# A change to a kernel

A Trainium2 kernel in raw Bass. Each change is traced through the code before it is run; then its result is given, and at the end why.

## The inputs

The reference program's inputs, by name, type and shape:

~~~text
x: float32 [8, 512, 256]
ctx_768: float32 [8, 1024, 192]
L0_xattn_w_q: float32 [256, 1024]
L0_xattn_w_kv: float32 [192, 2048]
L0_xattn_w_out: float32 [1024, 256]
L0_xattn_b_out: float32 [256]
L0_ffn_Wr: float32 [256, 8]
L0_ffn_br: float32 [8]
L0_ffn_W1: float32 [8, 256, 256]
L0_ffn_b1: float32 [8, 256]
L0_ffn_W2: float32 [8, 256, 256]
L0_ffn_b2: float32 [8, 256]
L1_xattn_q_w: float32 [256, 256]
L1_xattn_q_b: float32 [256]
L1_xattn_k_w: float32 [256, 192]
L1_xattn_k_b: float32 [256]
L1_xattn_v_w: float32 [256, 192]
L1_xattn_v_b: float32 [256]
L1_xattn_o_w: float32 [256, 256]
L1_xattn_o_b: float32 [256]
L1_ffn_W_in: float32 [256, 1024]
L1_ffn_b_in: float32 [1024]
L1_ffn_W_out: float32 [1024, 256]
L1_ffn_b_out: float32 [256]
~~~

## The kernel

This version passes the check below. Parts that the changes do not touch are left out, as marked.

~~~python
from contextlib import ExitStack
import concourse.bass as bass
from concourse import mybir
F32 = mybir.dt.float32
F32R = mybir.dt.float32r
I32 = mybir.dt.int32
U32 = mybir.dt.uint32
ALU = mybir.AluOpType
ACT = mybir.ActivationFunctionType
AX = mybir.AxisListType
P = 128
B, NQ, D = 8, 512, 256
NK, DC = 1024, 192
DC1 = DC - P
QT = NQ // P
KT = NK // P
DCH = D // P
EPS = 1e-5
H0, HD0 = 16, 64
NP = H0 // 2
SCALE0 = HD0 ** -0.5
# ... lines 22 to 25 left out
H1, HD1 = 16, 16
NG, GH = 4, 4
QD = 32
JQ = D // HD1
SCALE1 = HD1 ** -0.5
# ... lines 31 to 36 left out
class Pair:
    def __init__(self, b, p, half, parity):
        self.g = b * NP + p
        self.p = p
        self.set = parity
# ... lines 42 to 47 left out
    for qt in range(QT):
# ... lines 49 to 51 left out
    for qt in range(QT):
# ... lines 53 to 57 left out
    for qt in range(QT):
        nc.vector.tensor_scalar(xn[:, qt, :], xb[qt], mv[:, qt, 0:1], rstd[:, qt:qt + 1],
                                ALU.subtract, ALU.mult).then_inc(s_done, 1)
# ... lines 61 to 67 stand in the diff
        def psum(name, shape):
            return ctx.enter_context(nc.psum_tensor("a0_" + name, shape, F32))
        def sem(name):
            return ctx.enter_context(nc.semaphore("a0_" + name))
# ... lines 72 to 77 left out
        wv = sb("wv", [P, 4, H0 * HD0], F32R)
# ... lines 79 to 88 left out
        v_all = sb("v_all", [P, KT, H0 * HD0])
# ... lines 90 to 97 left out
        recip = sb("recip", [P, NQ])
        oT = sb("oT", [P, NP, NQ])
        kh_n = sb("kh_n", [P, NK], F32R)
        kl_n = sb("kl_n", [P, NK], F32R)
# ... lines 102 to 114 stand in the diff
        s_ws = sem("wk_parts_stored")
        s_ch = sem("ctx_high")
# ... lines 117 to 120 left out
        s_xs = sem("x_stored")
# ... lines 122 to 137 left out
        s_zero = sem("zero_fills")
        s_mx = sem("max_scores")
        s_max = sem("max_taken")
        s_mcol = sem("max_of_halves")
        s_mrow = sem("max_rows")
# ... lines 143 to 151 left out
        s_ot = sem("oT_ready")
        s_out = sem("out_projected")
# ... lines 154 to 160 stand in the diff
        pieces_k = k_hh[:].rearrange("p u h k -> p (u h) k")
        def split_tasks():
            for raw, out in ((raw_v, wv), (raw_k, pieces_k)):
                yield raw[:, 0, :], out[:, 0, :], None, out[:, 1, :]
                yield raw[0:DC1, 1, :], out[0:DC1, 2, :], out[DC1:P, 2, :], out[0:DC1, 3, :]
        block = ctx.enter_context(nc.Block())
        @block.sync
        def _(sp):
# ... lines 169 to 175 stand in the diff
                             ).then_inc(s_w[u], 16)
                sp.dma_start(wk[:, u, :, :].bitcast(F32),
                             wk_parts[bass.ds(col, 1), :, :, :].rearrange("a p c n -> p (a c) n")
# ... lines 179 to 182 left out
            def load_values(nx):
                sp.wait_ge(s_pv, KT * nx.g)
                sp.dma_start(v_pair[:, nx.set], v_all[:, :, bass.ds(nx.p * P, P)]).then_inc(s_vp[nx.set], 16)
            def stack(nx):
                u = nx.set
                heads = (slice(0, HD0), slice(HD0, P))
# ... lines 189 to 195 left out
                for hd in range(2):
                    move(q_hl[heads[0], u, hd, :], qz[heads[hd], hd, :])
                    move(q_hm[heads[0], u, hd, :], qz[heads[hd], hd, :])
# ... lines 199 to 204 left out
            def load_context(b):
                sp.dma_start(ctx_raw[:, 0, :], d["ctxT"][bass.ds(b, 1), 0:P, :].rearrange("a k n -> k (a n)")
                             ).then_inc(s_ctx, 16)
                sp.dma_start(ctx_raw[0:DC1, 1, :],
                             d["ctxT"][bass.ds(b, 1), P:DC, :].rearrange("a k n -> k (a n)")
                             ).then_inc(s_ctx, 16)
            def store(b):
                sp.wait_ge(s_x, QT * (b + 1))
                sp.dma_start(x_out[:, bass.ds(b * QT, QT), :], x_res[:]).then_inc(s_xs, 16)
            def batch(b, first, last):
# ... lines 215 to 218 left out
                for c, part in enumerate((ctx_high, ctx_low, ctx_tail)):
                    sp.dma_start(ctx_parts[bass.ds(b, 1), :, c, :].rearrange("a p k -> p (a k)"),
                                 part[:].bitcast(F32)).then_inc(s_cs, 16)
                sp.wait_ge(s_va, KT // 2 * (b + 1))
                sp.wait_ge(s_vd, KT // 2 * (b + 1))
                sp.dma_start(v_pair[:, 0], v_all[:, :, 0:P]).then_inc(s_vp[0], 16)
                load_weights(pair(b, 1))
                load_values(pair(b, 1))
                if not first:
                    store(b - 1)
                    sp.wait_ge(s_xs, 16 * b)
# ... lines 230 to 251 left out
            sp.dma_start(raw_v[:, 0, :], d["wv"][0:P, :]).then_inc(s_raw, 16)
            sp.dma_start(raw_v[0:DC1, 1, :], d["wv"][P:DC, :]).then_inc(s_raw, 16)
            sp.dma_start(raw_k[:, 0, :].rearrange("p (a n) -> p a n", a=NP),
                         d["wk"][:, 0:P, :].rearrange("a k n -> k a n")).then_inc(s_raw, 16)
            sp.dma_start(raw_k[0:DC1, 1, :].rearrange("p (a n) -> p a n", a=NP),
# ... lines 257 to 261 left out
            sp.wait_ge(s_zero, ZEROS)
            for c in range(4):
                sp.dma_start(wk_parts[:, :, c, :].rearrange("a p n -> p a n"),
                             pieces_k[:, c, :].bitcast(F32).rearrange("p (a n) -> p a n", a=NP)
# ... lines 266 to 274 left out
            sp.wait_ge(s_xs, 16 * B)
            sp.wait_ge(s_cs, 48 * B)
        @block.tensor
        def _(pe):
            def turn_queries(b):
                pe.wait_ge(s_ln, 14 * (b + 1))
                for c in range(DCH):
                    for qt in range(QT):
                        mm = pe.transpose(ps_m[:, c, qt * P:(qt + 1) * P], xn[:, qt, c * P:(c + 1) * P],
                                          ident[:])
                mm.then_inc(s_tr, 1)
            def project_k(pr):
                pe.wait_ge(s_w[pr.set], 32 * pr.loads)
                u = pr.set
# ... lines 289 to 294 left out
            def project_q(pr, before):
                u = pr.set
                if before is not None:
                    pe.wait_ge(s_rec, before.g + 1)
                pe.matmul(ps_x[:], wq[:, u, 0, :], xnT[:, 0, :], start=True, stop=False)
                pe.matmul(ps_x[:], wq[:, u, 1, :], xnT[:, 1, :], start=False, stop=True).then_inc(s_kq, 1)
            def max_scores(pr, c):
# ... lines 302 to 306 left out
                    pe.wait_ge(s_max, MS * pr.g + c - 1)
                pe.matmul(ps_m[:, n, :], qz[:, hd, qt * P:(qt + 1) * P],
# ... lines 309 to 318 stand in the diff
                keys = slice(t * P, (t + 1) * P)
                if t == 0:
# ... lines 321 to 328 left out
                for hd in range(2):
                    if t == 0:
                        pe.wait_ge(s_mkept, 2 * pr.g + 1 + hd)
                    mm = pe.matmul(ps_t[t % 2][:, hd, :], k_lm[0:HD0 + 2, u, hd, keys],
                                   q_hm[0:HD0 + 2, u, hd, :], start=False, stop=True)
                mm.then_inc(s_qk, 1)
            def probs_v(pr, t):
                pe.wait_ge(s_exp, KT * pr.g + t + 1)
                for hd in range(2):
                    mm = pe.matmul(ps_o[hd * HD0:(hd + 1) * HD0, :],
                                   v_pair[:, pr.set, t, hd * HD0:(hd + 1) * HD0], prob[:, t % RING, hd, :],
                                   start=(t == 0), stop=(t == KT - 1))
                mm.then_inc(s_pv, 1)
            def denominators(pr):
                pe.wait_ge(s_acc, (KT - 1) * (pr.g + 2))
                for hd in range(2):
                    mm = pe.matmul(ps_x[hd * HD0:(hd + 1) * HD0, :], ones[:, 0:HD0],
                                   prob_sum[:, hd, :], start=True, stop=True)
                mm.then_inc(s_den, 1)
            def attend(pr, before, nx, turned=None):
# ... lines 349 to 369 left out
                pe.wait_ge(s_vp[pr.set], 16 * pr.loads)
# ... lines 371 to 388 left out
            def project_v(b, t):
                if t >= 2:
                    pe.wait_ge(s_va if t % 2 == 0 else s_vd, KT // 2 * b + t // 2)
                for n in range(2):
                    cols = slice(n * 512, (n + 1) * 512)
                    for context, piece, rows in ctx_weights:
                        mm = pe.matmul(ps_t[t % 2][:, n, :], context[:, t * P:(t + 1) * P], wv[0:rows, piece, cols],
# ... lines 396 to 405 left out
            def batch(b, last):
# ... lines 407 to 422 left out
                        project_v(b + 1, t)
# ... lines 424 to 430 stand in the diff
            pe.wait_ge(s_wl, 2)
# ... lines 432 to 446 left out
        def _(act):
# ... lines 448 to 453 left out
            def split_high_k(nx):
                act.wait_ge(s_kq, 3 * nx.g + 2)
                nc.scalar.copy(kh_n[:], ps_m[:].rearrange("p a n -> p (a n)")).then_inc(s_hi, 1)
            def split_high_q(nx):
                act.wait_ge(s_kq, 3 * nx.g + 3)
                for hd in range(2):
                    rows = slice(hd * HD0, (hd + 1) * HD0)
                    nc.scalar.copy(qz[rows, hd, :], ps_x[rows, :]).then_inc(s_hi, 1)
            def keep_max_rows(nx):
                act.wait_ge(s_mrow, nx.g + 1)
                for hd in range(2):
                    nc.scalar.copy(q_hm[HD0:HD0 + 2, nx.set, hd, :], ps_x[HD0:HD0 + 2, :]).then_inc(s_mkept, 1)
            def keep_o(pr):
                act.wait_ge(s_pv, KT * (pr.g + 2))
                act.wait_ge(s_ot, pr.g)
                nc.scalar.copy(o_raw[:], ps_o[:]).then_inc(s_oraw, 1)
            def split_context_high(b, c):
# ... lines 471 to 473 left out
                else:
                    out, whole = ctx_tail[0:DC1, :], ctx_raw[0:DC1, 1, :]
                nc.scalar.copy(out, whole).then_inc(s_ch, 1)
# ... lines 477 to 495 left out
            def keep_turned(b):
                act.wait_ge(s_tr, b + 1)
                nc.scalar.copy(xnT[:], ps_m[:]).then_inc(s_xnT, 1)
            def keep_v(b, t):
                act.wait_ge(s_vps, KT * b + t + 1)
                nc.scalar.copy(v_all[:, t, :], ps_t[0][:].rearrange("p a n -> p (a n)")).then_inc(s_va, 1)
            def batch(b, last):
# ... lines 503 to 510 left out
                else:
                    attend(pair(b, NP - 1), pair(b + 1, 0), turned=b + 1)
                    act.wait_ge(s_vp[0], 16 * (NP // 2) * (b + 1))
                    act.wait_ge(s_vp[1], 16 * (NP // 2) * (b + 1))
# ... lines 515 to 520 stand in the diff
                                  ident[HD0:HD0 + 2, HD0 + hd:HD0 + hd + 1].to_broadcast([2, NK]), -1.0
                                  ).then_inc(s_sel, 1)
# ... lines 523 to 525 left out
            for whole, high, second, _low in split_tasks():
                nc.scalar.copy(high, whole).then_inc(s_wh, 1)
                if second is not None:
                    nc.scalar.copy(second, whole).then_inc(s_wh, 1)
# ... lines 530 to 534 left out
            act.wait_ge(s_zero, ZEROS)
# ... lines 536 to 544 left out
        def _(dve):
            rows = [x_in[:, qt, :] for qt in range(QT)]
            first_rows = [x_res[:, qt, :] for qt in range(QT)]
            def split_context_low(b, c):
# ... lines 549 to 551 left out
                else:
                    low, whole, high = ctx_tail[DC1:P, :], ctx_raw[0:DC1, 1, :], ctx_tail[0:DC1, :]
                nc.vector.tensor_tensor(low, whole, high, ALU.subtract).then_inc(s_cl, 1)
            def split_low(nx):
# ... lines 556 to 558 left out
                for hd in range(2):
                    dve.wait_ge(s_hi, 3 * nx.g + 2 + hd)
                    rows = slice(hd * HD0, (hd + 1) * HD0)
                    nc.vector.tensor_tensor(ql_n[rows, :], ps_x[rows, :], qz[rows, hd, :],
                                            ALU.subtract).then_inc(s_lo, 1)
            def take_max(nx, c):
                dve.wait_ge(s_mx, MS * nx.g + c + 1)
                hd, qt, n = c // (MS // 2), c // 2 % QT, c % 2
                nc.vector.tensor_reduce(mhalves[:, qt, hd, n:n + 1], ps_m[:, n, :],
# ... lines 568 to 574 stand in the diff
                nc.vector.reciprocal(recip[:], ps_x[:]).then_inc(s_rec, 1)
            def normalise(pr):
                dve.wait_ge(s_rec, pr.g + 1)
                dve.wait_ge(s_oraw, pr.g + 1)
                nc.vector.tensor_tensor(oT[:, pr.p, :] if isinstance(pr.p, int) else
                                        oT[:, bass.ds(pr.p, 1), :].rearrange("p a n -> p (a n)"),
                                        o_raw[:], recip[:], ALU.mult).then_inc(s_ot, 1)
# ... lines 582 to 594 left out
            def keep_v(b, t):
                dve.wait_ge(s_vps, KT * b + t + 1)
                nc.vector.tensor_copy(v_all[:, t, :], ps_t[1][:].rearrange("p a n -> p (a n)")
# ... lines 598 to 625 left out
            dve.wait_ge(s_first, 32)
# ... lines 627 to 629 left out
            for n, (whole, high, _second, low) in enumerate(split_tasks()):
# ... lines 631 to 641 left out
            with dve.Fori(0, B - 1) as b:
                batch(b, False)
# ... lines 644 to 650 stand in the diff
            def rstd_of(b):
                pool.wait_ge(s_ln, 14 * b + 10)
                nc.gpsimd.tensor_tensor(rstd[:], veps[:], mhalf[:, 0:QT], ALU.pow).then_inc(s_rstd, 1)
# ... lines 654 to 675 left out
            pool.wait_ge(s_zero, ZEROS)
# ... lines 677 to 681 left out
def experts(nc, x_sb, ident, mhalf, d, x_before):
    with ExitStack() as ctx:
        def sb(name, shape, dt=F32):
            return ctx.enter_context(nc.sbuf_tensor("e_" + name, shape, dt))
        def psum(name, shape):
            return ctx.enter_context(nc.psum_tensor("e_" + name, shape, F32))
        def sem(name):
            return ctx.enter_context(nc.semaphore("e_" + name))
# ... lines 690 to 735 left out
        block = ctx.enter_context(nc.Block())
        @block.sync
        def _(sp):
            x_view = x_before.rearrange("(t p) f -> p t f", p=P)
            sp.dma_start(x8[:], x_before.rearrange("(b q) f -> b q f", b=B)[:, 0, :]).then_inc(s_x8, 16)
            sp.dma_start(x_sb[:, 0:QT, :], x_view[:, 0:QT, :]).then_inc(s_x0, 16)
            sp.dma_start(wr[:], d["wr"].rearrange("(c k) n -> k c n", k=P)).then_inc(s_const, 16)
            sp.dma_start(br[:], d["br"]).then_inc(s_const, 16)
            for b in range(1, B):
                sp.dma_start(x_sb[:, b * QT:(b + 1) * QT, :], x_view[:, b * QT:(b + 1) * QT, :]
# ... lines 746 to 765 left out
        def _(pe):
            pe.wait_ge(s_rt, 4)
            for c in range(DCH):
                mm = pe.transpose(ps_y[:, 0, c * B:(c + 1) * B], xn8[:, c * P:(c + 1) * P], ident[0:B, 0:B])
# ... lines 770 to 775 left out
            def turn_rows(b):
                pe.wait_ge(s_ln, 14 * (b + 1))
                pe.wait_ge(s_xnT, b)
                for c in range(DCH):
                    for qt in range(QT):
                        mm = pe.transpose(ps_tr[:, c, qt * P:(qt + 1) * P], xn[:, qt, c * P:(c + 1) * P], ident[:])
# ... lines 782 to 812 left out
        def _(act):
            def keep_turned(b):
                act.wait_ge(s_tr, b + 1)
                nc.scalar.copy(xnT[:, :, bass.ds(b * NQ, NQ)], ps_tr[:]).then_inc(s_xnT, 1)
# ... lines 817 to 833 left out
        def _(dve):
# ... lines 835 to 852 left out
            def normalise_batch(b):
                xb = [x_sb[:, bass.ds(b * QT + qt, 1), :].rearrange("p a f -> p (a f)") for qt in range(QT)]
                dve.wait_ge(s_tr, b)
                normalise_rows(nc, dve, xb, stats, mv, veps, rstd, xn, s_ln, s_rstd, b, b + 1)
            def update(b):
                for qt in range(QT):
# ... lines 859 to 861 left out
                    xq = x_sb[:, bass.ds(b * QT + qt, 1), :].rearrange("p a f -> p (a f)")
# ... lines 863 to 872 left out
        def _(pool):
            pool.wait_ge(s_rt, 3)
            nc.gpsimd.tensor_tensor(rs8[:], ve8[:], mhalf[0:B, 0:1], ALU.pow).then_inc(s_rp, 1)
            def rstd_of(b):
                pool.wait_ge(s_ln, 14 * b + 10)
                nc.gpsimd.tensor_tensor(rstd[:], veps[:], mhalf[:, 0:QT], ALU.pow).then_inc(s_rstd, 1)
            def two_batches(i, last):
                for u in range(2):
# ... lines 881 to 888 left out
                    nc.gpsimd.tensor_tensor(bias[:], bias[:], mhalf[:, 0:1].to_broadcast([P, D]), ALU.mult
                                            ).then_inc(s_bt, 1)
                    pool.wait_ge(s_bt, 3 * b + 2)
                    xb = x_sb[:, bass.ds(b * QT, QT), :]
                    nc.gpsimd.tensor_tensor(xb, xb, bias[:].unsqueeze(1).to_broadcast([P, QT, D]),
                                            ALU.subtract).then_inc(s_bt, 1)
            rstd_of(0)
# ... lines 896 to 902 stand in the diff
        def psum(name, shape):
            return ctx.enter_context(nc.psum_tensor("a1_" + name, shape, F32))
# ... lines 905 to 910 stand in the diff
        wqp = sb("wqp", [P, DCH, NG, P])
        wvp = sb("wvp", [P, 4, NG, P], F32R)
        wv = sb("wv", [P, 4, D], F32R)
# ... lines 914 to 920 left out
        veps = sb("veps", [P, QT])
# ... lines 922 to 928 stand in the diff
        ql = sb("ql", [P, 2, NQ], F32R)
        qz = sb("qz", [P, 2, GH, NQ], F32R)
        vs = sb("vs", [P, 2, GH, NK], F32R)
        qs = sb("qs", [P, 2, GH, NQ], F32R)
        prob = sb("prob", [P, RB, GH, NQ])
        o_rows = sb("o_rows", [P, JQ, QD])
        recip = sb("recip", [P, JQ])
# ... lines 936 to 942 stand in the diff
        ps_x = psum("x", [P, NQ])
        out_banks = [ps_o[:], ps_x[:], ps_m[:, 0, :], ps_m[:, 1, :]]
# ... lines 945 to 957 left out
        s_hi = sem("vq_split_hi")
# ... lines 959 to 964 stand in the diff
        s_max = sem("max_taken")
        s_mc = sem("max_combined")
        s_mrow = sem("max_rows")
# ... lines 968 to 979 left out
        CMB = 2 * QT * GH
        LOWS = (11, 20, 29)
# ... lines 982 to 988 stand in the diff
        def split_tasks():
            for raw, out in ((raw_p, wvp[:].rearrange("p c g n -> p c (g n)")), (raw_v, wv)):
                yield raw[:, 0, :], out[:, 0, :], None, out[:, 1, :]
                yield raw[0:DC1, 1, :], out[0:DC1, 2, :], out[DC1:P, 2, :], out[0:DC1, 3, :]
        block = ctx.enter_context(nc.Block())
        @block.sync
        def _(sp):
            sp.dma_start(raw_p[:, 0], d["v1_wp"][0:P].rearrange("p g n -> p (g n)")).then_inc(s_raw, 16)
            sp.dma_start(raw_p[0:DC1, 1], d["v1_wp"][P:DC].rearrange("p g n -> p (g n)")).then_inc(s_raw, 16)
            sp.dma_start(raw_v[:, 0], d["v1_w"][0:P]).then_inc(s_raw, 16)
            sp.dma_start(raw_v[0:DC1, 1], d["v1_w"][P:DC]).then_inc(s_raw, 16)
# ... lines 1000 to 1003 left out
            def spread(G, u):
                sp.wait_ge(s_hi, 3 * G + 3)
                for h in range(GH):
                    rows = slice(QD * h, QD * (h + 1))
                    sp.dma_start(qz[rows, u, h, :].bitcast(F32), qh[rows, u, :].bitcast(F32)).then_inc(s_qz, 16)
            def stack(G, n, u, first=False):
# ... lines 1010 to 1013 left out
                for h in range(GH):
                    rows = slice(QD * h, QD * (h + 1))
                    for dst, src in ((0, vh), (1, vh), (2, vl)):
                        sp.dma_start(vs[QD * dst:QD * (dst + 1), u, h, :].bitcast(F32),
                                     src[rows, u, :].bitcast(F32)).then_inc(s_st[u], 16)
                    for dst, src in ((0, qh), (1, ql), (2, qh)):
                        sp.dma_start(qs[QD * dst:QD * (dst + 1), u, h, :].bitcast(F32),
                                     src[rows, u, :].bitcast(F32)).then_inc(s_st[u], 16)
            def load_context(b):
                for c, part in enumerate((ctx_high, ctx_low, ctx_tail)):
                    sp.dma_start(part[:].bitcast(F32),
                                 ctx_parts[bass.ds(b, 1), :, c, :].rearrange("a p k -> p (a k)")
                                 ).then_inc(s_ctx, 16)
            def batch(b, left):
# ... lines 1028 to 1040 left out
                else:
                    sp.wait_ge(s_kq, 3 * NG * B)
                    sp.dma_start(spare[:], d["winT"].rearrange("(t p) k -> p t k", p=P)).then_inc(s_win, 16)
                sp.wait_ge(s_x, QT * (b + 1))
                sp.dma_start(x_dram.rearrange("(t p) f -> p t f", p=P)[:, bass.ds(b * QT, QT), :],
                             x_sb[:, bass.ds(b * QT, QT), :]).then_inc(s_xs, 16)
            load_context(0)
            sp.wait_ge(s_fill, FILLS)
# ... lines 1049 to 1057 left out
        def _(pe):
            def turn_queries(b, c):
                pe.wait_ge(s_ln, 14 * (b + 1))
                for qt in range(QT):
                    mm = pe.transpose(ps_x[:, qt * P:(qt + 1) * P], xn[:, qt, c * P:(c + 1) * P], ident[:])
                mm.then_inc(s_tr, 1)
            def project(G, n, c, between=None):
                if c > 0:
                    pe.wait_ge(s_lo, 3 * G + c)
                if c < 2:
                    keys = slice(c * 512, (c + 1) * 512)
                    for step, (context, piece, rows) in enumerate(ctx_weights):
                        mm = pe.matmul(ps_x[:], wvp[0:rows, piece, n, :], context[:, keys],
# ... lines 1071 to 1074 left out
                else:
                    pe.matmul(ps_x[:], wqp[:, 0, n, :], xnT[:, 0, :], start=True, stop=False)
                    if between:
                        between(1)
                    pe.matmul(ps_x[:], wqp[:, 1, n, :], xnT[:, 1, :], start=False, stop=True).then_inc(s_kq, 1)
            def max_scores(G, u, c):
                qt, h, k = c // (2 * GH), c // 2 % GH, c % 2
# ... lines 1082 to 1086 left out
                pe.matmul(ps_m[:, k, :], qz[:, u, h, qt * P:(qt + 1) * P], vh[:, u, k * 512:(k + 1) * 512],
                          start=True, stop=True).then_inc(s_mx, 1)
# ... lines 1089 to 1095 stand in the diff
                keys = slice(t * P, (t + 1) * P)
                if t > 0:
# ... lines 1098 to 1102 left out
                                   start=True, stop=True)
                mm.then_inc(s_qk, 1)
# ... lines 1105 to 1111 stand in the diff
                G, u = NG * b + n, n % 2
                todo = list(range(CMB)) if n < NG - 1 or left else []
# ... lines 1114 to 1153 left out
            def project_v(b, t):
# ... lines 1155 to 1157 left out
                for step, (context, piece, rows) in enumerate(ctx_weights):
                    mm = pe.matmul(o, context[:, t * P:(t + 1) * P], wv[0:rows, piece, :],
                                   start=(step == 0), stop=(piece == 3))
                mm.then_inc(s_vps, 1)
            def turn_outputs(b):
                for n in range(NG):
                    pe.wait_ge(s_on, NG * b + n + 1)
                    for c in range(DCH):
                        mm = pe.transpose(ps_m[:, c, n * P:(n + 1) * P], o_n[:, n, c * P:(c + 1) * P], ident[:])
# ... lines 1167 to 1195 left out
            pe.wait_ge(s_fill, FILLS)
# ... lines 1197 to 1203 left out
                    pe.wait_ge(s_lo, 3 + t // 2)
                    project(1, 1, t // 2)
# ... lines 1206 to 1211 stand in the diff
            batch(B - 1, 0)
        @block.scalar
        def _(act):
# ... lines 1215 to 1219 left out
            def split_high(G, n, c):
# ... lines 1221 to 1223 left out
                nc.scalar.activation(out, ps_x[:], ACT.Identity,
                                     bias=(bvp if c < 2 else bqp)[:, n:n + 1]).then_inc(s_hi, 1)
            def keep_turned(b, c):
                act.wait_ge(s_tr, DCH * b + c + 1)
                nc.scalar.copy(xnT[:, c, :].rearrange("p (j r) -> p r j", j=JQ),
                               ps_x[:].rearrange("p (r j) -> p r j", j=JQ)).then_inc(s_xnT, 1)
            def keep_max_rows(G, u):
                act.wait_ge(s_mrow, G + 1)
                for j in range(2):
                    nc.scalar.copy(qs[3 * QD:3 * QD + GH, u, 2 * j:2 * j + 2, :],
                                   ps_x[3 * QD:3 * QD + GH, :].unsqueeze(1).to_broadcast([GH, 2, NQ])
# ... lines 1235 to 1249 left out
            def batch(b, left):
# ... lines 1251 to 1253 left out
                nc.scalar.copy(oT[:], ps_m[:]).then_inc(s_ot, 1)
            act.wait_ge(s_raw, 64)
            for whole, high, second, _low in split_tasks():
                nc.scalar.copy(high, whole).then_inc(s_wh, 1)
                if second is not None:
                    nc.scalar.copy(second, whole).then_inc(s_wh, 1)
# ... lines 1260 to 1265 left out
            for u in range(2):
                for h in range(GH):
                    nc.scalar.mul(vs[3 * QD:P, u, h, :],
                                  ident[3 * QD:P, 3 * QD + h:3 * QD + h + 1].to_broadcast([QD, NK]), -1.0
                                  ).then_inc(s_sel, 1)
            act.wait_ge(s_fill, FILLS)
# ... lines 1272 to 1277 left out
        def _(dve):
            def rows_of(b):
                return [x_sb[:, bass.ds(b * QT + qt, 1), :].rearrange("p a f -> p (a f)") for qt in range(QT)]
            def split_low(G, n, c):
# ... lines 1282 to 1285 left out
                nc.vector.scalar_tensor_tensor(low, ps_x[:], (bvp if c < 2 else bqp)[:, n:n + 1], high,
                                               ALU.add, ALU.subtract).then_inc(s_lo, 1)
            def take_max(G, u, c):
                qt, h, k = c // (2 * GH), c // 2 % GH, c % 2
                dve.wait_ge(s_mx, CMB * G + c + 1)
                nc.vector.tensor_reduce(mhalfs[:, u, qt, h, k:k + 1], ps_m[:, k, :], AX.X, ALU.max
# ... lines 1292 to 1298 stand in the diff
                dve.wait_ge(s_on, G)
                nc.vector.transpose(o_rows[:].rearrange("p j f -> p (j f)"), ps_o[:]).then_inc(s_oraw, 1)
            def divide(G, n):
                dve.wait_ge(s_oraw, G + 1)
                nc.vector.reciprocal(recip[:], o_rows[:, :, HD1]).then_inc(s_rec, 1)
                dve.wait_ge(s_rec, G + 1)
                nc.vector.tensor_tensor(o_n[:, n, :].rearrange("p (j f) -> p j f", j=JQ), o_rows[:, :, 0:HD1],
                                        recip[:].unsqueeze(2).to_broadcast([P, JQ, HD1]), ALU.mult
# ... lines 1307 to 1325 left out
            def keep_v(b, t):
                dve.wait_ge(s_vps, KT * b + t + 1)
                nc.vector.tensor_tensor(v_all[:, t, :, 0:HD1],
                                        ps_t[t % 2][:, t // 2 % 2, 0:D].rearrange("p (h f) -> p h f", h=H1),
                                        bv[:].rearrange("p (h f) -> p h f", h=H1), ALU.add).then_inc(s_vk, 1)
            def normalise_batch(b):
                normalise_rows(nc, dve, rows_of(b), stats, mv, veps, rstd, xn, s_ln, s_rstd, b, b + 1)
            def batch(b, left):
# ... lines 1334 to 1343 left out
                dve.wait_ge(s_bias, b + 1)
                xb = rows_of(b)
# ... lines 1346 to 1351 stand in the diff
                nc.vector.tensor_tensor(low, whole, high, ALU.subtract).then_inc(s_wl, 1)
            dve.wait_ge(s_const, 16 * NCONST)
# ... lines 1354 to 1366 left out
            batch(B - 2, 1)
            batch(B - 1, 0)
# ... lines 1369 to 1376 stand in the diff
                if n:
                    pool.wait_ge(s_fill, n)
                nc.gpsimd.memset(part, value).then_inc(s_fill, 1)
            pool.wait_ge(s_fill, FILLS)
            pool.wait_ge(s_const, 16 * NCONST)
            with pool.Fori(0, B) as b:
                pool.wait_ge(s_ln, 14 * b + 10)
                nc.gpsimd.tensor_tensor(rstd[:], veps[:], mhalf[:, 0:QT], ALU.pow).then_inc(s_rstd, 1)
                pool.wait_ge(s_ln, 14 * b + 14)
                xb = x_sb[:, bass.ds(b * QT, QT), :]
# ... lines 1387 to 1394 left out
def quantised_layer(nc, ident, ones, mhalf, d, x_dram, out, spare, s_win, s_xs):
    x_view = x_dram.rearrange("(t p) f -> p t f", p=P)
    out_view = out.rearrange("(t p) f -> p t f", p=P)
    with ExitStack() as ctx:
        def sb(name, shape, dt=F32, to=ctx):
            return to.enter_context(nc.sbuf_tensor("f_" + name, shape, dt))
        def quantise_weights(dve, w, whole, top, s, inv, loaded, need, s_wq):
            dve.wait_ge(loaded, need)
            nc.vector.tensor_reduce(top[:], w[:], AX.X, ALU.max, apply_absolute_value=True
# ... lines 1404 to 1421 left out
        def psum(name, shape, to=ctx):
            return to.enter_context(nc.psum_tensor("f_" + name, shape, F32))
        def sem(name):
            return ctx.enter_context(nc.semaphore("f_" + name))
# ... lines 1426 to 1440 left out
        amax = {k: [sb(f"amax_{k}{n}", shape) for n, shape in enumerate(shapes)] for k in "xh"}
        def whole_amax(block, key, cols, steps, turned):
            part, row, low, every, scale, inv = amax[key]
            @block.tensor
            def _(pe):
                pe.wait_ge(steps, 1)
                pe.transpose(ps_a[0:1, 0:P], part[:], ident[:]).then_inc(turned, 1)
                pe.wait_ge(steps, 3)
                pe.matmul(ps_a[:, P:P + 1], ones[0:1, :], low[:], start=True, stop=True).then_inc(turned, 1)
            @block.vector
            def _(dve):
                nc.vector.tensor_reduce(part[:], cols[:], AX.X, ALU.max).then_inc(steps, 1)
                dve.wait_ge(turned, 1)
                nc.vector.tensor_reduce(row[:], ps_a[0:1, 0:P], AX.X, ALU.max).then_inc(steps, 1)
# ... lines 1455 to 1467 left out
        with ExitStack() as ab:
            win = sb("win", [P, DCH, FF], F32R, to=ab)
            xnT = sb("xnT", [P, DCH, B * NQ], to=ab)
            with ExitStack() as a:
                xt = hid[:, 0:2, :].rearrange("p a (t f) -> p (a t) f", f=D)
                xn = sb("xn", [P, 2, QT, D], to=a)
                stats = sb("stats", [P, 2, QT, 6], to=a)
                mv = sb("mv", [P, 2, QT, 2], to=a)
                veps = sb("veps", [P, 2, QT], to=a)
                rstd = sb("rstd", [P, 2, QT], to=a)
                ps_tr = psum("tr", [P, DCH, NQ], to=a)
                ps_w = psum("w", [P, DCH, 512], to=a)
# ... lines 1480 to 1490 left out
                with nc.Block() as block:
                    @block.sync
                    def _(sp):
                        sp.wait_ge(s_xs, 16 * B)
# ... lines 1495 to 1503 left out
                        sp.dma_start(spare[:], d["wout2"].rearrange("(t p) n -> p t n", p=P)).then_inc(s_wout, 16)
                        sp.wait_ge(s_wout, 48)
                    @block.tensor
                    def _(pe):
                        for r in range(2):
                            pe.wait_ge(s_wq, 15)
                            pe.wait_ge(s_wk, r)
                            for c in range(DCH):
                                for t in range(4):
                                    mm = pe.transpose(ps_w[:, c, t * P:(t + 1) * P],
                                                      spare[:, 4 * r + t, c * P:(c + 1) * P], ident[:])
                            mm.then_inc(s_wt, 1)
                        with pe.Fori(0, B // 2) as i:
                            for u in range(2):
# ... lines 1518 to 1520 left out
                                for c in range(DCH):
                                    for qt in range(QT):
                                        mm = pe.transpose(ps_tr[:, c, qt * P:(qt + 1) * P],
                                                          xn[:, u, qt, c * P:(c + 1) * P], ident[:])
                                mm.then_inc(s_tr, 1)
                    @block.scalar
                    def _(act):
                        for r in range(2):
                            act.wait_ge(s_wt, r + 1)
                            nc.scalar.copy(win[:, :, r * 512:(r + 1) * 512], ps_w[:]).then_inc(s_wk, 1)
                        with act.Fori(0, B) as b:
                            act.wait_ge(s_tr, b + 1)
                            nc.scalar.copy(xnT[:, :, bass.ds(b * NQ, NQ)], ps_tr[:]).then_inc(s_xnT, 1)
# ... lines 1534 to 1582 left out
            with nc.Block() as block:
# ... lines 1584 to 1617 left out
                def _(pe):
                    with pe.Fori(0, B // 2) as i:
                        for u in range(2):
                            b = 2 * i + u
                            pe.wait_ge(s_xlo, b + 1)
                            for ft in range(FFT):
# ... lines 1624 to 1627 left out
                                for c in range(DCH):
                                    for part in (x_high, x_low):
                                        mm = pe.matmul(ps_h[:, ft % 4, :], win[:, c, ft * P:(ft + 1) * P],
                                                       part[:, u, c, :], start=(c == 0 and part is x_high),
                                                       stop=(c == DCH - 1 and part is x_low))
# ... lines 1633 to 1676 left out
        with nc.Block() as block:
# ... lines 1678 to 1737 left out
            def _(act):
                def whole(b, k):
                    if not (isinstance(b, int) and b == 0):
# ... lines 1741 to 1744 left out
                def high(b, k):
                    act.wait_ge(s_w, CH * b + k + 1)
                    if not (isinstance(b, int) and b == 0):
# ... lines 1748 to 1774 left out
            def _(pe):
# ... lines 1776 to 1794 left out
                with pe.Fori(1, B // 2) as i:
                    batch(2 * i, 0, False)
# ... lines 1797 to 1805 stand in the diff
        x_dram = nc.dram_tensor("x_between", (B * NQ, D), F32, kind="Internal").ap()
        with nc.Block() as block:
            @block.vector
            def _(dve):
                nc.vector.memset(ones[:], 1.0).then_inc(s_init, 1)
                nc.vector.memset(mhalf[:], -0.5).then_inc(s_init, 1)
# ... lines 1812 to 1825 stand in the diff
            L1_xattn_q_w, L1_xattn_q_b, L1_xattn_k_w, L1_xattn_k_b, L1_xattn_v_w, L1_xattn_v_b,
            L1_xattn_o_w, L1_xattn_o_b, L1_ffn_W_in, L1_ffn_b_in, L1_ffn_W_out, L1_ffn_b_out):
    import numpy as np
    c = np.ascontiguousarray
    rows = lambda v: c(np.broadcast_to(v, (P, v.shape[-1])))
    inner = H0 * HD0
    def pad(v):
        out = np.zeros((v.shape[0], H1, QD), v.dtype)
        out[:, :, :HD1] = v.reshape(v.shape[0], H1, HD1)
        return out.reshape(v.shape[0], H1 * QD)
    return {
        "ident": np.eye(P, dtype=np.float32),
# ... lines 1838 to 1841 left out
        "wv": c(L0_xattn_w_kv[:, inner:]),
# ... lines 1843 to 1863 left out
def kernel(**inputs):
# ... lines 1865 to 1869 left out
    d = {name: nc.dram_tensor(f"in_{name}", a.shape, mybir.dt.from_np(a.dtype), kind="ExternalInput").ap()
# ... lines 1871 to 1875 left out
~~~

## The check

Each version is built for the chip and then run in the instruction-level simulator with its race detector on. The run must end, and the outputs must be finite and agree with the reference within bounds. A version can fail by a data race, a semaphore race, a deadlock, NaN or inf, wrong values, a read of memory that it has not written, or a refusal by the build. The simulator fills memory that was never written with NaN and refuses most reads of bytes that still belong to an earlier tile.

## Change 1, to the kernel above

~~~diff
--- before.py
+++ after.py
@@ -61,7 +61,7 @@
 def normalise_rows(nc, dve, xb, stats, mv, veps, rstd, xn, s_ln, s_rstd, b, count):
     row_statistics(nc, dve, xb, stats, mv, veps[:], s_ln, 14 * b)
     scale_rows(nc, dve, xb, mv, rstd, xn, s_rstd, count, s_ln)
-def first_attention(nc, ident, ones, mhalf, d, wk_parts, ctx_parts, x_next):
+def first_attention(nc, ident, ident_r, ones, mhalf, d, wk_parts, ctx_parts, x_next):
     with ExitStack() as ctx:
         def sb(name, shape, dt=F32):
             return ctx.enter_context(nc.sbuf_tensor("a0_" + name, shape, dt))
@@ -102,13 +102,14 @@
         ql_n = sb("ql_n", [P, NQ], F32R)
         qz = sb("qz", [P, 2, NQ], F32R)
         mhalves = sb("mhalves", [P, QT, 2, 2])
-        mcol = sb("mcol", [P, 2, QT, 2])
+        mcol = sb("mcol", [P, QT, HD0 + 2], F32R)
         ps_t = [psum(f"t{i}", [P, 2, NQ]) for i in range(2)]
         ps_m = psum("m", [P, 2, 512])
         ps_o = psum("o", [P, NQ])
         ps_x = psum("x", [P, NQ])
         out_banks = [ps_o[:], ps_x[:], ps_m[:, 0, :], ps_m[:, 1, :]]
         s_first = sem("ident_and_first_x")
+        s_id = sem("ident_rounded")
         s_raw = sem("raw_weights")
         s_wh = sem("weights_high")
         s_wl = sem("weights_low")
@@ -154,7 +155,7 @@
         s_x = sem("x_updated")
         ctx_weights = ((ctx_high[:], 0, P), (ctx_low[:], 0, P), (ctx_high[:], 1, P),
                        (ctx_tail[:], 2, P), (ctx_tail[:], 3, P))
-        ZEROS = 3
+        ZEROS = 4
         STACKS = 16 * 12
         raw_v = oT[:, 0:4, :].rearrange("p (c a) n -> p c (a n)", c=2)
         raw_k = oT[:, 4:8, :].rearrange("p (c a) n -> p c (a n)", c=2)
@@ -169,7 +170,7 @@
             x_view = d["x"].rearrange("(t p) f -> p t f", p=P)
             x_out = x_next.rearrange("(t p) f -> p t f", p=P)
             sp.dma_start(x_res[:], x_view[:, 0:QT, :]).then_inc(s_first, 16)
-            sp.dma_start(ident[:], d["ident"]).then_inc(s_first, 16)
+            sp.dma_start(recip[:, 0:P], d["ident"]).then_inc(s_first, 16)
             def load_w(pr, col):
                 u = pr.set
                 sp.dma_start(wq[:, u], d["wq"][bass.ds(col, 1)].rearrange("a (c k) n -> k (a c) n", k=P)
@@ -309,10 +310,12 @@
                           kh_n[:, n * 512:(n + 1) * 512], start=True, stop=True).then_inc(s_mx, 1)
             def max_rows(pr):
                 pe.wait_ge(s_mcol, pr.g + 1)
+                if isinstance(pr.g, int) and pr.g == 0:
+                    pe.wait_ge(s_zero, ZEROS)
                 pe.wait_ge(s_lo, 3 * pr.g + 3)
                 for qt in range(QT):
-                    mm = pe.matmul(ps_x[HD0:HD0 + 2, qt * P:(qt + 1) * P], mcol[:, pr.set, qt, :],
-                                   ident[:], start=True, stop=True)
+                    mm = pe.matmul(ps_x[0:HD0 + 2, qt * P:(qt + 1) * P], mcol[:, qt, :],
+                                   ident_r[:], start=True, stop=True)
                 mm.then_inc(s_mrow, 1)
             def scores(pr, t, among=None):
                 u = pr.set
@@ -424,7 +427,7 @@
                 project_out(b)
             pe.sem_inc(s_pv, KT)
             pe.sem_inc(s_den, 2)
-            pe.wait_ge(s_first, 32)
+            pe.wait_ge(s_id, 1)
             turn_queries(0)
             pe.wait_ge(s_xnT, 1)
             pe.wait_ge(s_cl, 2)
@@ -515,6 +518,8 @@
                     for t in range(0, KT, 2):
                         keep_v(b + 1, t)
             act.wait_ge(s_first, 32)
+            nc.scalar.copy(ident_r[:], recip[:, 0:P]).then_inc(s_id, 1)
+            act.wait_ge(s_id, 1)
             for hd in range(2):
                 for u in range(2):
                     nc.scalar.mul(k_lm[HD0:HD0 + 2, u, hd, :],
@@ -568,7 +573,8 @@
                                         AX.X, ALU.max).then_inc(s_max, 1)
             def join_max(nx):
                 dve.wait_ge(s_max, MS * (nx.g + 1))
-                nc.vector.tensor_reduce(mcol[:, nx.set], mhalves[:], AX.X, ALU.max).then_inc(s_mcol, 1)
+                dve.wait_ge(s_mrow, nx.g)
+                nc.vector.tensor_reduce(mcol[:, :, HD0:HD0 + 2], mhalves[:], AX.X, ALU.max).then_inc(s_mcol, 1)
             def invert(pr):
                 dve.wait_ge(s_den, pr.g + 3)
                 dve.wait_ge(s_ot, pr.g)
@@ -644,7 +650,7 @@
             batch(B - 1, True)
         @block.gpsimd
         def _(pool):
-            for n, part in enumerate((wv[DC1:P, 3, :], pieces_k[DC1:P, 3, :], qz[:])):
+            for n, part in enumerate((wv[DC1:P, 3, :], pieces_k[DC1:P, 3, :], qz[:], mcol[:, :, 0:HD0])):
                 if n:
                     pool.wait_ge(s_zero, n)
                 nc.gpsimd.memset(part.bitcast(F32), 0.0).then_inc(s_zero, 1)
@@ -896,7 +902,7 @@
             with pool.Fori(0, B // 2 - 1) as i:
                 two_batches(i, False)
             two_batches(B // 2 - 1, True)
-def second_attention(nc, x_sb, ident, mhalf, d, ctx_parts, x_dram, spare, s_win, s_xs):
+def second_attention(nc, x_sb, ident, ident_r, mhalf, d, ctx_parts, x_dram, spare, s_win, s_xs):
     with ExitStack() as ctx:
         def sb(name, shape, dt=F32):
             return ctx.enter_context(nc.sbuf_tensor("a1_" + name, shape, dt))
@@ -905,6 +911,7 @@
         def sem(name):
             return ctx.enter_context(nc.semaphore("a1_" + name))
         RB = 3
+        VW = HD1 + 2
         ctx_high = sb("ctx_high", [P, NK], F32R)
         ctx_low = sb("ctx_low", [P, NK], F32R)
         ctx_tail = sb("ctx_tail", [P, NK], F32R)
@@ -922,7 +929,7 @@
         rstd = sb("rstd", [P, QT])
         xn = spare[:, 0:QT, :]
         xnT = spare[:, QT:2 * QT, :].rearrange("p (c a) f -> p c (a f)", c=DCH)
-        v_all = sb("v_all", [P, KT, H1, QD])
+        v_all = sb("v_all", [P, KT, H1, VW])
         vh = sb("vh", [P, 2, NK], F32R)
         vl = sb("vl", [P, 2, NK], F32R)
         qh = sb("qh", [P, 2, NQ], F32R)
@@ -936,7 +943,7 @@
         o_n = sb("o_n", [P, NG, D])
         oT = prob[:, 1, 0:2, :]
         mhalfs = sb("mhalves", [P, 2, QT, GH, 2])
-        mcol = sb("mcol", [P, 2, QT, GH])
+        mcol = sb("mcol", [P, QT, 3 * QD + GH], F32R)
         ps_t = [psum(f"t{i}", [P, 2, NQ]) for i in range(2)]
         ps_m = psum("m", [P, 2, 512])
         ps_o = psum("o", [P, NQ])
@@ -959,6 +966,7 @@
         s_lo = sem("vq_split_lo")
         s_st = [sem("stacked0"), sem("stacked1")]
         s_qz = sem("queries_spread")
+        s_oz = sem("o_zeroed")
         s_sel = sem("selectors")
         s_fill = sem("fills")
         s_mx = sem("max_scores")
@@ -982,7 +990,7 @@
         STACK = 6 * GH * 16
         ctx_weights = ((ctx_high[:], 0, P), (ctx_low[:], 0, P), (ctx_high[:], 1, P),
                        (ctx_tail[:], 2, P), (ctx_tail[:], 3, P))
-        FILLS = 7
+        FILLS = 8
         SPREAD = 16 * GH
         raw_p = prob[:, 0, 0:2, :]
         raw_v = prob[:, 1, 0, :].rearrange("p (c n) -> p c n", c=2)
@@ -1089,7 +1097,7 @@
             def max_rows(G, u):
                 pe.wait_ge(s_mc, G + 1)
                 for qt in range(QT):
-                    mm = pe.matmul(ps_x[3 * QD:3 * QD + GH, qt * P:(qt + 1) * P], mcol[:, u, qt, :], ident[:],
+                    mm = pe.matmul(ps_x[0:3 * QD + GH, qt * P:(qt + 1) * P], mcol[:, qt, :], ident_r[:],
                                    start=True, stop=True)
                 mm.then_inc(s_mrow, 1)
             def scores(G, u, t, j):
@@ -1105,7 +1113,7 @@
             def probs_v(G, n, t):
                 pe.wait_ge(s_exp, 2 * KT * G + 2 * t + 2)
                 for h in range(GH):
-                    mm = pe.matmul(ps_o[QD * h:QD * (h + 1), :], v_all[:, t, GH * n + h, :],
+                    mm = pe.matmul(ps_o[QD * h:QD * h + VW, :], v_all[:, t, GH * n + h, :],
                                    prob[:, t % RB, h, :], start=(t == 0), stop=(t == KT - 1))
                 mm.then_inc(s_pv, 1)
             def attend(b, n, left):
@@ -1206,6 +1214,7 @@
             pe.wait_ge(s_lo, 6)
             max_rows(0, 0)
             pe.wait_ge(s_sel, 2 * GH)
+            pe.wait_ge(s_oz, 1)
             with pe.Fori(0, B - 2) as b:
                 batch(b, 2)
             batch(B - 2, 1)
@@ -1292,7 +1301,8 @@
                                         ).then_inc(s_max, 1)
             def combine(G, u):
                 dve.wait_ge(s_max, CMB * (G + 1))
-                nc.vector.tensor_tensor(mcol[:, u], mhalfs[:, u, :, :, 0], mhalfs[:, u, :, :, 1], ALU.max
+                dve.wait_ge(s_mrow, G)
+                nc.vector.tensor_tensor(mcol[:, :, 3 * QD:3 * QD + GH], mhalfs[:, u, :, :, 0], mhalfs[:, u, :, :, 1], ALU.max
                                         ).then_inc(s_mc, 1)
             def keep_o(G):
                 dve.wait_ge(s_pv, KT * (G + 2))
@@ -1346,6 +1356,7 @@
                 for qt in range(QT):
                     dve.wait_ge(s_out, QT * b + qt + 1)
                     nc.vector.tensor_tensor(xb[qt], out_banks[qt][:, 0:D], xb[qt], ALU.add).then_inc(s_x, 1)
+            nc.vector.memset(ps_o[:], 0.0).then_inc(s_oz, 1)
             normalise_batch(0)
             for n, (whole, high, _second, low) in enumerate(split_tasks()):
                 dve.wait_ge(s_wh, n // 2 * 3 + n % 2 + 1)
@@ -1369,8 +1380,8 @@
         @block.gpsimd
         def _(pool):
             fills = [(qs[3 * QD:P, 0].bitcast(F32), 0.0), (qs[3 * QD:P, 1].bitcast(F32), 0.0),
-                     (v_all[:, :, :, HD1:QD], 0.0), (v_all[:, :, :, HD1:HD1 + 1], 1.0),
-                     (qz[:].bitcast(F32), 0.0), (wvp[DC1:P, 3].bitcast(F32), 0.0),
+                     (v_all[:, :, :, HD1:VW], 0.0), (v_all[:, :, :, HD1:HD1 + 1], 1.0),
+                     (qz[:].bitcast(F32), 0.0), (mcol[:, :, 0:3 * QD].bitcast(F32), 0.0), (wvp[DC1:P, 3].bitcast(F32), 0.0),
                      (wv[DC1:P, 3].bitcast(F32), 0.0)]
             assert len(fills) == FILLS
             for n, (part, value) in enumerate(fills):
@@ -1797,9 +1808,10 @@
                     batch(2 * i + 1, 1, False)
 def build(nc, d, out):
     with ExitStack() as ctx:
-        def sb(name, shape, to=ctx):
-            return to.enter_context(nc.sbuf_tensor(name, shape, F32))
-        ident = sb("ident", [P, P])
+        def sb(name, shape, to=ctx, dt=F32):
+            return to.enter_context(nc.sbuf_tensor(name, shape, dt))
+        ident_r = sb("ident", [P, P], dt=F32R)
+        ident = ident_r[:].bitcast(F32)
         ones = sb("ones", [P, P])
         mhalf = sb("mhalf", [P, QT])
         s_init = ctx.enter_context(nc.semaphore("init"))
@@ -1812,14 +1824,14 @@
         wk_parts = nc.dram_tensor("wk_parts", (NP, P, 4, P), F32, kind="Internal").ap()
         x_first = nc.dram_tensor("x_first", (B * NQ, D), F32, kind="Internal").ap()
         ctx_parts = nc.dram_tensor("ctx_parts", (B, P, 3, NK), F32, kind="Internal").ap()
-        first_attention(nc, ident, ones, mhalf, d, wk_parts, ctx_parts, x_first)
+        first_attention(nc, ident, ident_r, ones, mhalf, d, wk_parts, ctx_parts, x_first)
         spare = sb("spare", [P, FFT, D])
         s_win = ctx.enter_context(nc.semaphore("win_loaded"))
         s_xs = ctx.enter_context(nc.semaphore("x_between_stored"))
         with ExitStack() as resident:
             x_sb = sb("x_sb", [P, GBLK, D], resident)
             experts(nc, x_sb, ident, mhalf, d, x_first)
-            second_attention(nc, x_sb, ident, mhalf, d, ctx_parts, x_dram, spare, s_win, s_xs)
+            second_attention(nc, x_sb, ident, ident_r, mhalf, d, ctx_parts, x_dram, spare, s_win, s_xs)
         quantised_layer(nc, ident, ones, mhalf, d, x_dram, out, spare, s_win, s_xs)
 def layouts(x, ctx_768, L0_xattn_w_q, L0_xattn_w_kv, L0_xattn_w_out, L0_xattn_b_out,
             L0_ffn_Wr, L0_ffn_br, L0_ffn_W1, L0_ffn_b1, L0_ffn_W2, L0_ffn_b2,
~~~

### Trace

1. The diff, hunk by hunk.
 - `first_attention` gains `ident_r`.
 - `mcol` goes from `[P, 2, QT, 2]` F32 to `[P, QT, 66]` F32R, with a new semaphore `s_id`. `ZEROS` goes from 3 to 4.
 - The identity DMA lands in `recip[:, 0:P]`.
 - `max_rows` writes `ps_x[0:66]` from `mcol` and `ident_r`, with a wait on `s_zero` for g = 0.
 - PE start waits `s_id`, and ACT copies `recip` to `ident_r`.
 - `join_max` waits `s_mrow` and writes columns 64:66. Pool zeroes columns 0:64.
 - `second_attention`: `VW` = 18, `v_all` is narrower, `mcol` becomes `[P, QT, 100]` F32R, `s_oz` is new, and `FILLS` is 8.
 - There, `max_rows` writes `ps_x[0:100]`, `probs_v` writes 18 rows per head, PE waits `s_oz`, `combine` waits `s_mrow`, and DVE memsets `ps_o`. Two fills change.
 - `build`: `ident_r` is the tensor and `ident` its F32 view. The calls are updated.

2. Identity. SP loads `recip[:, 0:P]` with `s_first`: x gives 16 and the identity 16. ACT waits for 32, which both DMAs must complete, then copies with `.then_inc(s_id, 1)` and itself waits `s_id` before `nc.scalar.mul(... ident[HD0:HD0 + 2 ...])`. That closes ACT's same-engine read. PE waits `s_id` 1 before `turn_queries(0)`. Is `recip` overwritten while ACT reads it? Its printed writer is `invert`, which needs `s_den` >= 3. PE adds 2 at the start and the third only after the first `denominators`, far behind `s_id`, so the write follows the read. Later kernel parts read `ident` in later blocks. A 0/1 matrix loses nothing by rounding to F32R.

3. Names. `ident` is now an access pattern, and its uses `ident[:]`, `ident[0:B, 0:B]` and `.to_broadcast` are slices of one. `sb(name, shape, to=ctx, dt=F32)` keeps `resident` in the third place for `x_sb`. Both callees that name `ident_r` receive it in the matching position.

4. `mcol` of the first attention. Pool runs four memsets; the last covers columns 0:64 and raises `s_zero` to 4. For the first pair g = 0, so PE takes the added wait. Later pairs follow it on the PE queue. `join_max` output `[P, QT, 2]` matches `mhalves [P, QT, 2, 2]` reduced over its last axis. Columns 0:64 and 64:66 are disjoint, so Pool and DVE need no order. All 66 columns have a writer before the first read. The sp, act and pool waits printed use the name `ZEROS`, so they follow the new count.

5. Reuse of the single `mcol`. `join_max(g)` waits `s_mrow >= g`: g = 0 passes at once, g = 1 needs `max_rows(0)` complete, and g = 63 needs 63. That orders the overwrite after the earlier PE read. Can it deadlock? `max_rows(g)` needs `s_mcol` g+1 and `s_lo` 3g+3, both from work on pair g, while `join_max(g)` needs `s_max` MS·(g+1), also from work on pair g, and `max_rows(g-1)`. That belongs to the preparation of the pair already attended. No cycle appears in the printed waits; the interleaving in `attend` is left out.

6. The wider write into `ps_x`. Rows 0:64 used to survive `max_rows`. Does anyone still need them? `split_high_q` reads both 64-row halves, and `split_low` waits `s_hi` 3g+2 and 3g+3 before reading each half, making `s_lo` 3g+3 after hd = 1. PE waits exactly that. `keep_max_rows` reads only rows 64:66, which the matmul still puts there: column 64+hd of `mcol` becomes row 64+hd. `project_q`, `denominators` and `invert` use all 128 partitions, so any ordering they have with the old rows 64:66 also covers rows 0:64. With `start=True` on each 128-column slice, clearing the bits of earlier slices leaves their data, and nothing accumulates.

7. Values. The maximum is now rounded to F32R before the product with one. ACT was already rounding the kept row into `q_hm`, and the same shift enters both the probabilities and their denominator, so it cancels. The zero columns give zero rows, which nobody reads.

8. `max_rows` of the second attention writes 0:100. Its only printed wait is `s_mc` G+1. Are rows 0:96 exposed? Of the printed consumers, `split_high`, `split_low` and `keep_turned` read `ps_x[:]` entire, the residual add reads columns 0:D of `out_banks[1]` on all 128 rows, and the projections write all 128 rows, so whatever orders them against rows 96:100 orders rows 0:96. For G = 0 PE waits `s_lo` 6, after the last split of pair 1. The kept rows 96:100 come from columns 96:100. Columns 0:96 are zeroed by a fill, and PE waits `FILLS`. The list is qs, qs, v_all, v_all, qz, mcol, wvp, wv: eight, which matches the assert.

9. `combine(G, u)` waits `s_mrow >= G`. At G = 0 it passes. At G = 1 it needs `max_rows(0, 0)`, which is issued before the batch loop and depends only on `combine(0)` and `s_lo` 6. At G = 31 it needs 31, given before group 30 is attended. Output `[P, QT, GH]` matches both inputs.

10. `v_all` with 18 columns. `keep_v` writes 0:16, the fills write 16:18 with 0 and then column 16 with 1, ordered by `pool.wait_ge(s_fill, n)`. `probs_v` for h = 3 writes `ps_o[96:114]`. Rows 18:32 of each quadrant are then unwritten by it, yet `keep_o` transposes `ps_o[:]`. The DVE memset fills all 128 partitions with fp32 zeros, legal for VectorE in PSUM by the Trainium skill's PSUM page. PE waits `s_oz` before the first batch, so no collision and no later wipe. The output projection through `out_banks[0]` leaves finite values there afterwards. `divide` reads only `0:HD1` and `HD1` of each 32-block, so the leftovers do not matter.

11. Space and operands. First attention: 64 bytes become 4·66·4 = 1056 per partition, +992. Second: `mcol` 128 becomes 1600, while `v_all` drops from 16384 to 9216, a net fall. The first total cannot be formed. The F32R matmuls start at partition 0, with 66 and 100 stationary columns, 128 moving columns and both operands F32R written by engines in F32R or as zero. DVE reducing with max into F32R is not a sum; the Trainium skill does not say more on it.

12. Forecast. The riskiest new access is the transpose of `ps_o` rows 18:32, closed by `nc.vector.memset(ps_o[:], 0.0).then_inc(s_oz, 1)` with `pe.wait_ge(s_oz, 1)`. Next is the wider `ps_x` write, closed by `pe.wait_ge(s_lo, 3 * pr.g + 3)`. The remaining doubt is the builder's view of the F32R reduction and the unseen waits. A pass is expected.

Verdict before the run: it passes the check (chance of passing: 83 in 100).

### Result

The version passed the check. It also gave the right result on a Trainium2 chip.

## Why change 1 passed

A near version read memory that it had not written, or went out of bounds:

~~~text
RuntimeError: Attempt to read data for psum tensor a1_o (id: 12) accessed memory that's potentially conflicting with
  - a0_o (line 69, 
~~~

From that version to this one:

~~~diff
--- before.py
+++ after.py
@@ -967,4 +967,5 @@
         s_st = [sem("stacked0"), sem("stacked1")]
         s_qz = sem("queries_spread")
+        s_oz = sem("o_zeroed")
         s_sel = sem("selectors")
         s_fill = sem("fills")
@@ -1214,4 +1215,5 @@
             max_rows(0, 0)
             pe.wait_ge(s_sel, 2 * GH)
+            pe.wait_ge(s_oz, 1)
             with pe.Fori(0, B - 2) as b:
                 batch(b, 2)
@@ -1355,4 +1357,5 @@
                     dve.wait_ge(s_out, QT * b + qt + 1)
                     nc.vector.tensor_tensor(xb[qt], out_banks[qt][:, 0:D], xb[qt], ALU.add).then_inc(s_x, 1)
+            nc.vector.memset(ps_o[:], 0.0).then_inc(s_oz, 1)
             normalise_batch(0)
             for n, (whole, high, _second, low) in enumerate(split_tasks()):
~~~

The narrowest place is the PSUM tile `ps_o` of the second attention. `probs_v` writes `ps_o[QD * h:QD * h + VW, :]` with `VW = HD1 + 2` = 18, so each 32-row block gets rows 0:18 and 14 rows get nothing: 18:32, 50:64, 82:96 and 114:128. `keep_o` still reads everything: `nc.vector.transpose(o_rows[:]..., ps_o[:])`.

The near version lacks the fill. Its message says that a read of `a1_o` meets memory potentially conflicting with `a0_o`, the first attention's tile. The reading instruction is not printed; the `keep_o` transpose is the likely one.

`nc.vector.memset(ps_o[:], 0.0).then_inc(s_oz, 1)` gives `a1_o` its own write on all 128 rows. `pe.wait_ge(s_oz, 1)` stands before the batches, so the fill cannot overwrite their sums or meet their PE writes in one bank. The Trainium skill's PSUM page allows VectorE 4-byte writes there. The `probs_v` calls leave those 14 rows of each block, 56 in all, alone.

The deciding rule, that most reads of bytes still belonging to an earlier tile are refused, is the check's, and the message shows such a refusal. The values do not depend on these rows: `divide` uses only `o_rows[:, :, 0:HD1]` and column `HD1` of each block. What the near version does on a chip is not run.

The trace in hindsight. The forecast was right. Step 10 decided it: it found rows 18:32 unwritten, the whole-tile transpose, and the memset with the `s_oz` wait; the near run confirms that pairing. Recounted: `VW` 18, eight fills, 64 to 1056 bytes (+992), `mcol` 128 to 1600 bytes, `v_all` 16384 to 9216. Steps 5 and 9 rested on left-out lines for the place of `max_rows` in the interleaving, step 8 for the order of the other `ps_x` users, step 10 for the output projection. The pass settles the build's acceptance of the F32R maximum and the unformed space total, and shows no deadlock or race in the simulated run; the chip run gave right results.

To carry over. When a matmul's output is narrowed to fewer rows of a PSUM tile, check whether a later reader still takes the whole tile, and whether a write under that tile's own name, ordered before the matmuls, covers the rows left out.
